# A change to a kernel

A Trainium2 kernel in raw Bass. Each change is traced through the code before it is run; then its result is given, and at the end why.

## The inputs

From the reference program:

~~~python
kernel_name = 'mk_adj_preln_d1_adj_256_38f256'
_drawn_inputs = setup_inputs
def setup_inputs(seed: int = 0):
    np.random.seed(seed)
    _w = jnp.asarray
    def _rec_inputs():
        import jax
        import jax.numpy as jnp
        _gk = jax.random.key(seed)
        x = -0.0005207 + 1.001 * jax.random.normal(jax.random.fold_in(_gk, 1), (8192, 256), jnp.float32)
        _w = (1.0 + jnp.arange(8192, dtype=jnp.float32)) ** -0.5
        _w = _w / _w.mean()
        _pij = jnp.clip(0.000488281 * _w[:, None] * _w[None, :], 0.0, 1.0)
        _a = jax.random.uniform(jax.random.fold_in(_gk, 2), (8192, 8192)) < _pij
        _a = jnp.logical_or(_a, jnp.eye(8192, dtype=bool))
        _af = _a.astype(jnp.float32)
        adj = _af
        return x, adj
    x, adj = _rec_inputs()
    def _L0_gnn_setup():
        import jax, jax.numpy as jnp
        import numpy as np
        N = 8192
        F = 256
        NEG_INF = -9000000000000000.0
        ALPHA = 0.2
        THRESH = 1e-06
        key = jax.random.key(seed)
        k1, k2, k3, k4 = jax.random.split(key, 4)
        x = jax.random.normal(k1, (N, F), jnp.float32)
        h0 = jax.random.normal(k2, (N, F), jnp.float32)
        limit = float(np.sqrt(6.0 / (2 * F + 1)) * 1.414)
        a = jax.random.uniform(k3, (2 * F, 1), jnp.float32, -limit, limit)
        temp = jnp.zeros((5,), jnp.float32)
        adj = jax.random.bernoulli(k4, 0.005, (N, N)).astype(jnp.float32)
        adj = jnp.maximum(adj, jnp.eye(N, dtype=jnp.float32))
        return {'x': x, 'h0': h0, 'a': a, 'temp': temp, 'adj': adj, 'l': 1}
    _L0_gnn_all = _L0_gnn_setup()
    _L0_gnn_in = {k: v for k, v in _L0_gnn_all.items() if k in ('h0', 'a', 'temp', )}
    del _L0_gnn_all
    return {
        "x": x,
        "adj": adj,
        "L0_gnn_h0": _L0_gnn_in["h0"],
        "L0_gnn_a": _L0_gnn_in["a"],
        "L0_gnn_temp": _L0_gnn_in["temp"],
    }
def setup_inputs(seed=0):
    import zlib
    import numpy as np
    out = dict(_drawn_inputs(seed))
    spreads = {'L0_gnn_temp': (0.0, 0.8)}
    factors = {}
    for name, (base, spread) in spreads.items():
        noise = np.random.default_rng([zlib.crc32(name.encode()), seed]).standard_normal(out[name].shape)
        drawn = base * np.exp(spread * noise) if base else spread * noise
        out[name] = jnp.asarray(drawn.astype(out[name].dtype))
    for name, factor in factors.items():
        out[name] = (out[name] * factor).astype(out[name].dtype)
    return out
~~~

## The kernel

This version passes the check below. Parts that the changes do not touch are left out, as marked.

~~~python
import concourse.bass as bass
from concourse import mybir
from contextlib import ExitStack
fp32 = mybir.dt.float32
i32 = mybir.dt.int32
bf16 = mybir.dt.bfloat16
ALU = mybir.AluOpType
ACT = mybir.ActivationFunctionType
AX = mybir.AxisListType
def adj_preln_kernel(nc, x, adj, h0, a, temp, out):
    N, F = x.shape
    P = 128
    NT = N // P
# ... lines 14 to 16 left out
    HALF = N // 2
    NG = NT // GT
    NS = NT - 1
    CW = 1024
    CB = CW // P
    CP = N // CW // 2
# ... lines 23 to 25 left out
    HEAD = 8
    KG = 4
    KC0 = KR + 2
    RING = 4
    FW = 512
    NB = N // FW
    EMPTY = float(-2 ** (NB + 8))
    J0 = float(127 * FW - 1)
    OUT = float(2 * N)
# ... lines 35 to 41 left out
    with ctx:
# ... lines 43 to 48 left out
        haug_d = nc.dram_tensor("haug_d", (N, AUG), fp32).ap()
        feat_d = nc.dram_tensor("feat_d", (N, F), fp32).ap()
        f2_d = nc.dram_tensor("f2_d", (NT, P), fp32).ap()
        dense_d = nc.dram_tensor("dense_d", (N, F), fp32).ap()
        pt_d = nc.dram_tensor("pt_d", (NT, P, N), fp32).ap()
        sc_d = nc.dram_tensor("sc_d", (P, N), fp32).ap()
# ... lines 55 to 63 left out
        INVZ = sb("INVZ", [P, NT])
# ... lines 65 to 81 left out
        ZQ = sb("ZQ", [P, NT, 2])
        CTL = sb("CTL", [1, NT, 2], i32)
        ARR = sb("ARR", [1, NT], i32)
        kcc = sb("kcc", [1, 2])
        FLG = sb("FLG", [1, NT])
        LIST = sb("LIST", [1, NT], i32)
        COUNT = sb("COUNT", [1, 1], i32)
        R = sb("R", [P, 6 * CW + 2 * CB * AUG + AUG])
        W2 = sb("W2", [P, 2, N])
        X = R[:, 0:2 * GT * F].rearrange("p (u b f) -> p u b f", u=2, b=GT)
        HO = 2 * GT * F
        H = R[:, HO:HO + 2 * GT * AUG].rearrange("p (u b f) -> p u b f", u=2, b=GT)
# ... lines 94 to 101 left out
        F2B = W2[:, 1, :]
# ... lines 103 to 106 left out
        RINGS = [(R[:] if v < 2 else W2F)[:, (v % 2) * KF:(v % 2 + 1) * KF].rearrange("p (k f) -> p k f", k=KS1) for v in range(RING)]
        XR, H0R, FR, OR = (W2F[:, 2 * KF + i * RING * F:2 * KF + (i + 1) * RING * F].rearrange("p (v f) -> p v f", v=RING) for i in range(4))
        RWR = W2F[:, 2 * KF + 4 * RING * F:2 * KF + 4 * RING * F + RING * P].rearrange("p (v e) -> p v e", v=RING)
        TR = W2F[:, 2 * KF + 4 * RING * F + RING * P:2 * KF + 4 * RING * F + RING * P + 2 * F].rearrange("p (u f) -> p u f", u=2)
        SG = sb("SG", [P, 2, N], bf16)
# ... lines 112 to 157 left out
        IDT = sb("IDT", [P, RING], i32)
        IDR = sb("IDR", [P, RING, KR], i32)
        WSR = sb("WSR", [P, RING, KR])
# ... lines 161 to 183 left out
        ksm = sb("ksm", [1, 8])
        back = sb("back", [1, NT])
        ONE_R = sb("ONE_R", [1, NT])
        lkey = sb("lkey", [1, 3, NT])
# ... lines 188 to 208 left out
        class Steps:
            def __init__(self, eng, s, base, per):
                self.eng, self.s, self.base, self.per, self.k = eng, s, base, per, 0
            def mark(self, ins):
                self.k += 1
                ins.then_inc(self.s, 1)
            def need(self):
                self.eng.wait_ge(self.s, self.base + self.k)
            def __call__(self, ins):
                self.mark(ins)
                self.need()
            def end(self):
                assert self.k == self.per, self.k
# ... lines 222 to 238 left out
        f2_stored = sem("f2_stored")
# ... lines 240 to 244 left out
        f2b_loaded = sem("f2b_loaded")
        sg_ready = [[sem(f"sg_ready{u}{h}") for h in range(2)] for u in range(2)]
# ... lines 247 to 253 left out
        def at_least(eng, s, v):
            if not (isinstance(v, int) and v <= 0):
# ... lines 256 to 258 left out
        def signs(act, t, q, u, h):
            act.wait_ge(adj_loaded[u][h], 16 * q + 16)
            nc.scalar.activation(SG[:, u, half(h)], W2[:, u, half(h)], ACT.Sign, scale=2.0 ** 100,
                                 bias=ABOVE[:], accum_out=DEG[:, u, h:h + 1]).then_inc(sg_ready[u][h], 1)
            if h == 0:
                nc.scalar.mul(SDG[:, u], ident[:], DROP[:, bass.ds(t + 1, 1)]).then_inc(self_ready, 1)
        def fold(pe, t, q, u, b0, b1):
# ... lines 266 to 268 left out
            for b in range(b0, b1):
                if b % (NB // 2) == 0:
                    pe.wait_ge(sg_ready[u][b // (NB // 2)], q + 1)
# ... lines 272 to 278 left out
        def prepare_sync(sp):
            sp.dma_start(SELF[:], adj.rearrange("a b -> (a b)")[0:N * N:N + 1].rearrange("(t p) -> p t", p=P), allow_slow_non_contiguous=True).then_inc(diag_loaded, 16)
            sp.dma_start(a_row[:], a.rearrange("f one -> one f").broadcast_to([P, 2 * F])).then_inc(consts_loaded, 16)
            sp.dma_start(temp_b[:], temp.rearrange("(one k) -> one k", one=1).broadcast_to([P, 5])).then_inc(consts_loaded, 16)
# ... lines 283 to 293 left out
        def prepare_gpsimd(pool):
# ... lines 295 to 301 left out
            nc.gpsimd.memset(ONE_R[:], 1.0)
# ... lines 303 to 310 left out
            nc.gpsimd.memset(FLG[:, 0:1], 0.0)
            nc.gpsimd.memset(CTL[:, 0], 1)
# ... lines 313 to 321 left out
            nc.gpsimd.iota(OFFS[:].rearrange("one (g s) -> one g s", s=FW // P), pattern=[[0, NT * P // FW], [-P, FW // P]], base=FW - P, channel_multiplier=0).then_inc(tri_set, 1)
# ... lines 323 to 325 left out
            nc.gpsimd.memset(SLOTW[:, KC - 1:KC], float(2 - KC))
            nc.gpsimd.affine_select(out=TRI[:], in_=TRI[:], compare_op=ALU.is_gt, fill=0.0, base=0,
                                    pattern=[[1, P]], channel_multiplier=-1)
            nc.gpsimd.iota(back[:], pattern=[[-1, NT]], base=NT, channel_multiplier=0, allow_small_or_imprecise_dtypes=True)
# ... lines 330 to 371 left out
        def prepare_vector(dve):
            step = Steps(dve, prep_step, 0, 4 + 10 * NG)
# ... lines 374 to 386 left out
            def norm(g):
                u = g % 2
                dve.wait_ge(sqrt_made, g + 1)
                step(nc.vector.reciprocal(sm[:, u, 2], sm[:, u, 1]))
                step(nc.vector.tensor_tensor(sm[:, u, 3], sm[:, u, 2], sm[:, u, 0], ALU.mult))
                step(nc.vector.tensor_tensor(sm[:, u, 2], sm[:, u, 3], sm[:, u, 1], ALU.add))
                step(nc.vector.reciprocal(sm[:, u, 3], sm[:, u, 2]))
# ... lines 394 to 396 left out
            def dots(g, b0, b1):
# ... lines 398 to 400 left out
                else:
                    step.need()
                for b in range(b0, b1):
                    for k, (col, w) in enumerate(((COL_F1, a_row[:, 0:F]), (COL_F2, a_row[:, F:2 * F]))):
                        ins = nc.vector.scalar_tensor_tensor(jnk[:, 2 * (b - b0) + k], H[:, u, b, 0:F], 1.0, w, ALU.mult, ALU.mult,
                                                             accum_out=H[:, u, b, col:col + 1])
# ... lines 407 to 415 left out
            for b in range(NB):
                nc.vector.tensor_scalar_mul(FOLD[:, b], ident[:], float(2 ** (b + 8)))
# ... lines 418 to 423 left out
            step(nc.vector.reciprocal(coe[:], one_m[:]))
# ... lines 425 to 427 left out
            for g in range(NG):
# ... lines 429 to 434 left out
                if g == 0:
                    own = Steps(dve, self_step, 0, 2)
                    dve.wait_ge(diag_loaded, 16)
                    own(nc.vector.tensor_scalar(SELF[:], SELF[:], 0.0, None, ALU.is_gt))
                    own(nc.vector.tensor_scalar(SELF2[:], SELF[:], 2 * NEG, -NEG, ALU.mult, ALU.add))
                    nc.vector.tensor_tensor(DROP[:], DROP[:], SELF[:], ALU.mult).then_inc(drop_set, 1)
                    own.end()
            step.end()
            dve.wait_ge(h_done[1], NG // 2)
            step = Steps(dve, self_step, 2, 4)
# ... lines 445 to 448 left out
            step(nc.vector.tensor_scalar(SELF2[:], SELF[:], 2.0, float(-N), ALU.mult, ALU.add))
            step.end()
# ... lines 451 to 471 left out
        NCH = N // FW
# ... lines 473 to 496 left out
        s1_step = sem("s1_step")
        s2_step = sem("s2_step")
        s3_step = sem("s3_step")
        def turns(eng, body, head, stop, last, between=None):
            for t in range(head):
                body(t, t // 2, t % 2, lambda l: 0 <= t - l < NS)
# ... lines 503 to 507 left out
            for t in range(stop, last):
                body(t, t // 2, t % 2, lambda l: 0 <= t - l < NS)
        def earlier(t, q, u, l):
            return t - l, q - (l + 1 - u) // 2, (u + l) % 2
        def slots_of(eng, t):
            return eng.value_load(CTL[0:1, bass.ds(t, 1), 0:1].rearrange("a b c -> a (b c)"), min_val=1, max_val=KS1)
        def arrival_of(eng, t):
            return eng.value_load(CTL[0:1, bass.ds(t, 1), 1:2].rearrange("a b c -> a (b c)"), min_val=16, max_val=16 * KS1 * NT)
        def gather_slots(pool, t, g, ids, table, w, arrived, **limit):
            slots = slots_of(pool, t)
            def one(k):
# ... lines 519 to 522 left out
            def some(k):
                for i in range(k, k + KG):
                    one(i)
# ... lines 526 to 541 left out
                        if i == k:
                            do(i)
                        else:
                            with eng.If(slots > i + 1):
                                do(i)
                    if k + KG < KR:
                        some(k + KG)
            some(KG)
        def diagonals(act, t, u, weights, begun, done):
            slots = slots_of(act, t)
            def one(k):
                nc.scalar.mul(DG[:, u, k], ident[:], weights[:, k:k + 1])
            first_slots(act, slots, one)
            act.drain().then_inc(begun, 1)
            other_slots(act, slots, one)
            act.drain().then_inc(done, 1)
        def first_products(pe, slots, u, g):
            nc.tensor.matmul(ACCS[u], ZB[:], COLS[:, 0:F], start=True, stop=False)
            first_slots(pe, slots, lambda k: nc.tensor.matmul(ACCS[u], DG[:, u, k], g[:, k, 0:F], start=False, stop=False))
        def other_products(pe, slots, u, g, rw, done):
            other_slots(pe, slots, lambda k: nc.tensor.matmul(ACCS[u], DG[:, u, k], g[:, k, 0:F], start=False, stop=False))
            nc.tensor.matmul(ACCS[u], rw, g[:, KR, 0:F], start=False, stop=True).then_inc(done, 1)
        with nc.Block() as block:
            @block.sync
# ... lines 566 to 576 stand in the diff
                            sp.wait_ge(prod_ready, 3)
                        else:
                            at_least(sp, feat_made, ts - 1)
                        sp.dma_start(HTS[:, us], haug_d[bass.ds(ts * P + P, P), :]).then_inc(own_h_loaded[us], 16)
                    if 0 <= t < NT if isinstance(t, int) else True:
                        at_least(sp, turned0, t - 1)
                        sp.dma_start(SCB[:, u], sc_d[:, bass.ds(t * P, P)]).then_inc(scb_loaded[u], 16)
                    if 0 <= t - 3 < NT if isinstance(t, int) else True:
                        sp.wait_ge(ptb_ready, t - 2)
                        sp.dma_start(pt_d[0, :, bass.ds(t * P - 3 * P, P)], PTB[:, 1 - u]).then_inc(ptb_kept[1 - u], 16)
                    if live(4):
                        ts, qs, us = earlier(t, q, u, 4)
                        sp.wait_ge(feat_made, ts + 1)
                        sp.dma_start(feat_d[bass.ds(ts * P + P, P), :], FTS[:, us]).then_inc(feat_kept[us], 16)
                    if live(-4):
                        for h in range(2):
                            sp.wait_ge(sg_ready[u][h], q + 2)
                            sp.dma_start(W2[:, u, half(h)], adj[bass.ds(t * P + 5 * P, P), half(h)]).then_inc(adj_loaded[u][h], 16)
                sp.wait_ge(f2_copied, 1)
                sp.dma_start(f2_d, f2t[:]).then_inc(f2_stored, 16)
                for w in range(2):
                    sp.sem_inc(ptb_kept[w], 16)
                sp.wait_ge(f2_stored, 16)
                f2_row = f2_d.rearrange("t p -> (t p)").rearrange("(one n) -> one n", one=1)
# ... lines 601 to 612 left out
                for h in range(2):
                    sp.wait_ge(sg_ready[0][h], 1)
# ... lines 615 to 618 left out
                for h in range(2):
                    sp.wait_ge(sg_ready[1][h], 1)
# ... lines 621 to 624 left out
                turns(sp, body, 4, NS - 5, NS + 4)
                sp.wait_ge(feat0_made, 1)
                sp.dma_start(feat_d[0:P, :], FTS[:, 1]).then_inc(feat0_kept, 16)
                for u in range(2):
                    sp.wait_ge(feat_kept[u], 16 * ((NS + 1 - u) // 2))
# ... lines 630 to 632 left out
            def _(act):
                prepare_scalar(act)
                def weights(t, q, u):
                    act.wait_ge(top_ready, t + 1)
                    nc.scalar.activation(WS[:, u], SCR[:, u], ACT.Exp, bias=msm[:, u, 1:2],
                                         accum_out=msm[:, u, 2:3]).then_inc(w_made, 1)
                    act.wait_ge(w_made, t + 1)
                    nc.scalar.activation(WQ[:], WS[:, u], ACT.Square, accum_out=msm[:, u, 3:4])
# ... lines 641 to 646 left out
                    nc.scalar.copy(ZQ[:, bass.ds(t + 1, 1)].rearrange("p a k -> p (a k)"), msm[:, u, 2:4]).then_inc(lists_kept, 1)
# ... lines 648 to 652 left out
                def weigh0(j, n, w):
                    act.wait_ge(scb_loaded[w], 16 * n + 16)
                    nc.scalar.activation(SCB[:, w], SCB[:, w], ACT.Exp, bias=M0[:, 17:18], accum_out=ZB0[:, bass.ds(j, 1)]).then_inc(sq0_made, 1)
                    act.wait_ge(sq0_made, 2 * j + 1)
                    nc.scalar.activation(SQB, SCB[:, w], ACT.Square, accum_out=QB0[:, bass.ds(j, 1)]).then_inc(sq0_made, 1)
# ... lines 658 to 686 left out
                with act.Fori(1, NS // 2 - 1) as q:
                    for u in range(2):
                        body(2 * q + u, q, u, True)
                first_half(NS - 3, NS // 2 - 1, 0)
                signs(act, NS - 1, NS // 2, 0, 1)
                with act.Fori(NS // 2 - 1, NS // 2 + 1) as q:
                    for u in range(2):
                        body(2 * q + u, q, u, False)
                body(NS + 1, NS // 2 + 1, 0, False)
                keep0(NT - 1, NT // 2 - 1, 1)
            @block.gpsimd
            def _(pool):
                prepare_gpsimd(pool)
                def body(t, q, u, live):
                    pool.wait_ge(ctl_ready, t + 1)
                    pool.wait_ge(prod_ready, t + 1)
                    gather_slots(pool, t + 1, G[:, u], IDS[:, u], haug_d, AUG, gathered[u], bounds_check=N - 1, oob_is_err=False)
                    pool.wait_ge(tail_ready, t + 1)
                    pool.sem_inc(tail_begun, 1)
                    gather_tail(pool, G[:, u], IDT[:, u:u + 1], haug_d, AUG, gathered[u], bounds_check=N - 1, oob_is_err=False)
                turns(pool, body, 0, NS - 1, NS)
            @block.tensor
            def _(pe):
# ... lines 710 to 762 left out
                pe.sem_inc(prod_ready, 2)
                for u in range(2):
                    pe.wait_ge(h_done[u], NG // 2)
                nc.tensor.transpose(BUILD[0][0:NT, 0:P], F2[:], ident[:]).then_inc(f2_turned, 1)
                nc.tensor.matmul(ACC0, ZB[:], COLS[:, 0:F], start=True, stop=False)
                pe.wait_ge(f2_copied, 1)
                build(0, 1)
                edges(0, 0)
                build(1, NCH // 2)
                fold(pe, 1, 0, 1, 0, NB)
                build(NCH // 2, NCH // 2 + 2)
                edges(1, 1)
                build(NCH // 2 + 2, NCH)
                fold(pe, 2, 1, 0, 0, NB)
                fold(pe, 3, 1, 1, 0, NB // 2)
                with pe.Fori(1, NS // 2 - 1) as q:
                    for u in range(2):
                        body(2 * q + u, q, u, lambda l: True)
                for t in range(NS - 3, NS + 3):
                    body(t, t // 2, t % 2, lambda l: 0 <= t - l < NS)
                nc.tensor.matmul(ACC0, ZB[:], COLS[:, 0:F], start=False, stop=True).then_inc(acc0_ready, 1)
            @block.vector
            def _(dve):
                prepare_vector(dve)
# ... lines 787 to 792 stand in the diff
                    tc, qc, uc = earlier(t, q, u, 3)
                    kk = K if isinstance(t, int) and t < HEAD else KL
                    per = 29 + 4 * (kk > 16)
                    A_ = Steps(dve, s1_step, t * 33 if kk > 16 else t * 29 + 4 * HEAD, per)
                    B_, C_ = (Steps(dve, s_, t_ * n_, n_) for s_, t_, n_ in ((s2_step, tb, 4), (s3_step, tc, 7)))
                    m, s = msm[:, ub], msm[:, uc]
                    col = bass.ds(t + 1, 1)
                    cb, cc = bass.ds(tb + 1, 1), bass.ds(tc + 1, 1)
                    deg, want, n, neq, n_all, D, pre, left, end = (cnt[:, i:i + 1] for i in range(9))
                    invz, q_z, coef = (s[:, i:i + 1] for i in range(4, 7))
                    ke, kb = KE[:, u:u + 1], KE[:, ub:ub + 1]
                    scr = SCR[:, ub, 0:K]
                    if on:
                        dve.wait_ge(folded, t + 1)
                        tt(deg, DEG[:, u, 0:1], DEG[:, u, 1:2], ALU.add).then_inc(deg_taken, 1)
                    if on:
                        A_.mark(mx(FOUND[:, 0:8], KP[u]))
                    if on_b:
                        dve.wait_ge(gathered[ub], arrival_of(dve, tb + 1))
                        ts(M24[:], IOTAK, kb, G[:, ub, KR, COL_F2:COL_F2 + 1], ALU.is_equal, ALU.mult)
                        tt(U[:], G[:, ub, 0:KR, COL_F2], MASKD[:, ub], ALU.mult).then_inc(parts_ready, 1)
                    if on:
                        A_.need()
                        dve.wait_ge(deg_taken, t + 1)
                        ts(want, deg, SELF2[:, col], HOLD[:, col], ALU.subtract, ALU.max)
                        swap(KB[:, 0], FOUND[:, 0:8], KP[u], EMPTY).then_inc(keys_taken[u], 1)
# ... lines 819 to 829 stand in the diff
                            A_.mark(swap(KB[:, 1], FOUND[:, 8:16], KB[:, 0], EMPTY))
                            A_.need()
# ... lines 832 to 837 stand in the diff
                            A_.need()
                    if on:
                        A_.mark(nc.vector.tensor_copy(KI[:, 0:kk], FOUND[:, 0:kk]))
# ... lines 841 to 846 stand in the diff
                        A_.mark(ts(KS[:, 0:kk], KI[:, 0:kk], 9, None, ALU.arith_shift_right))
# ... lines 848 to 853 stand in the diff
                    if on:
                        A_.need()
                        ts(NCODE[:, 0:kk], KS[:, 0:kk], -1.0, -2.0 ** (NB - 1), ALU.mult, ALU.add)
                        A_.mark(ts(CODES[:, 0:kk], KS[:, 0:kk], 2.0 ** (NB - 1), None, ALU.add))
# ... lines 858 to 872 stand in the diff
                    if on_c:
                        C_.need()
                        C_.mark(stt(coef, SW[:, cc], invz, coef, ALU.mult, ALU.add))
                    if on:
                        A_.need()
                        A_.mark(ts(E9[:, 0:2 * kk], BITS[:, 0:2 * kk].bitcast(i32), 23, 9,
                                   ALU.logical_shift_right, ALU.logical_shift_left))
                    if on:
                        A_.need()
                        tt(TWO[:, 0:kk], E9[:, kk:2 * kk], E9[:, 0:kk], ALU.is_lt)
                        A_.mark(tt(JK[:, 0, 0:2 * kk].rearrange("p (e k) -> p e k", e=2), E9[:, 0:2 * kk].rearrange("p (e k) -> p e k", e=2),
                                   CI[:, 0:kk].rearrange("p (e k) -> p e k", e=1).broadcast_to([P, 2, kk]), ALU.add))
                    if on:
                        A_.need()
                        A_.mark(tt(JK[:, 0, kk:2 * kk], JK[:, 0, kk:2 * kk], TWO[:, 0:kk], ALU.mult))
                    if on:
                        A_.need()
                    if on_c:
                        C_.need()
                        dve.wait_ge(own_h_loaded[uc], 16 * qc + 16 + 16 * uc)
                        C_.mark(ts(T0[:], HTS[:, uc, 0:F], coef, None, ALU.mult))
                    if on:
                        A_.mark(mx(TOPR[:, 0:8], JK[:, 0, 0:2 * kk]))
                        A_.need()
                    if on_c:
                        C_.need()
                        dve.wait_ge(prod_ready, tc + 3)
                        C_.mark(stt(T0[:], ACCS[uc], invz, T0[:], ALU.mult, ALU.add))
                    if on_b:
                        dve.wait_ge(w_spread, tb + 1)
                        stt(JNKW[:], IOTAK, kb, SPW, ALU.is_equal, ALU.mult, accum_out=WE[:, cb]).then_inc(we_made, 1)
                    if on:
                        A_.mark(swap(JK[:, 1, 0:2 * kk], TOPR[:, 0:8], JK[:, 0, 0:2 * kk], 0.0))
                        A_.need()
                    if on_c:
                        C_.need()
                        at_least(dve, feat_kept[uc], 16 * qc)
                        C_.mark(ts(FTS[:, uc], T0[:], -THRESH, THRESH, ALU.max, ALU.min))
                    if on:
                        A_.mark(mx(TOPR[:, 8:16], JK[:, 1, 0:2 * kk]))
                        A_.need()
                    if on_c:
                        C_.need()
                        tt(FTS[:, uc], T0[:], FTS[:, uc], ALU.subtract).then_inc(feat_made, 1)
                    if on:
                        if kk > 16:
                            A_.mark(swap(JK[:, 0], TOPR[:, 8:16], JK[:, 1], 0.0))
                            A_.need()
                        if kk > 16:
                            A_(mx(TOPR[:, 16:24], JK[:, 0]))
                        A_(ts(TOP[:], TOPR[:], J0, 0.0, ALU.subtract, ALU.max))
                        A_(stt(VAL[:], TOP[:], 0.0, ONES_K[:], ALU.is_gt, ALU.mult, accum_out=n))
                        A_(stt(neq, n, 2.0, want, ALU.mult, ALU.not_equal))
                        A_.mark(stt(n_all, neq, DENSE, n, ALU.mult, ALU.add))
                        A_.mark(stt(ED[:, 0:K], TOP[:], 1.0 + OUT, VAL[:], ALU.subtract, ALU.mult))
                        A_.need()
                        ts(RC[:], NEGD[:], n_all, 0.0, ALU.add, ALU.max).then_inc(counts_ready, 1)
                        ts(PENM[:, u], VAL[:], 2 * NEG, -NEG, ALU.mult, ALU.add)
                        if on_b:
                            dve.wait_ge(lists_kept, tb + 1)
                        ts(IDS[:, u], ED[:, 0:KR], OUT, None, ALU.add)
                        dve.wait_ge(sums_made, t + 1)
                        A_(stt(JNKD[:], SUMS[:, 0:KC], float(P), SLOTW[:], ALU.is_gt, ALU.mult, accum_out=D))
                        A_.mark(ts(CTL[0:1, col, 0], D[0:1], 1.0, None, ALU.add))
                        A_.mark(stt(JNKP[:, 0:KC - 1], IOTAE[:, 0:KC - 1], D, SUMS[:, KC + 1:2 * KC], ALU.is_equal, ALU.mult, accum_out=pre))
                        ts(FLG[0:1, col], SUMS[0:1, KC - 1:KC], float(P), None, ALU.is_gt)
                        A_.mark(ts(left, n_all, D, 0.0, ALU.subtract, ALU.max))
                        A_.need()
                        dve.sem_inc(ctl_ready, 1)
                        A_.mark(ts(AGE[:], IOTAE[:], pre, None, ALU.is_ge))
                        A_.mark(tt(end, pre, left, ALU.add))
                        A_.mark(tt(ED[:, K + 1:K + 2], pre, D, ALU.subtract))
                        A_.need()
                        stt(RE[:, u], IOTAE[:], end, AGE[:], ALU.is_lt, ALU.mult).then_inc(edges_ready, 1)
                        A_.mark(stt(kcc[:, u:u + 1], D[0:1], 1.0, kcc[:, u:u + 1], ALU.add, ALU.add))
                        ts(MASKD[:, u], IOTAE[:, 0:KR], D, None, ALU.is_lt)
                        A_.need()
                        ts(CTL[0:1, col, 1], kcc[:, u:u + 1], 16.0, None, ALU.mult)
                        dve.wait_ge(spread, t + 1)
                        A_.mark(ts(ke, SPR[:, K + 1:K + 2], -1.0, PIDX[:], ALU.mult, ALU.add))
                        A_.mark(ts(ROWE[:, col], SPR[:, K:K + 1], 0.0, None, ALU.add))
                        A_.need()
                        A_(stt(JNKV[:], IOTAK, ke, SPR[:, 0:K], ALU.is_equal, ALU.mult, accum_out=VE[:]))
                        ts(IDT[:, u:u + 1], VE[:], OUT, None, ALU.add).then_inc(tail_ready, 1)
                        if on_b:
                            dve.wait_ge(rw_ready, tb + 1)
                        ts(RT[:, u], IOTA1[:], ROWE[:, col], None, ALU.is_equal)
                        A_.end()
                    if on_b:
                        B_.end()
                    if on_c:
                        C_.end()
                top0 = Steps(dve, self_step, 6, 2)
                def leak0(c0, c1):
                    for c in range(c0, c1):
                        dve.wait_ge(sc_made, c + 1)
                        stt(SC0[c % NSC], SC0[c % NSC], ALPHA, SC0[c % NSC], ALU.mult, ALU.max).then_inc(sc_leaky, 1)
                        dve.wait_ge(sc_leaky, 2 * c + 1)
                        nc.vector.reduce_max(M0[:, c:c + 1], SC0[c % NSC], AX.X).then_inc(sc_leaky, 1)
                    if c1 == NCH:
                        dve.wait_ge(sc_leaky, 2 * NCH)
                        top0(nc.vector.reduce_max(M0[:, 16:17], M0[:, 0:NCH], AX.X))
                        top0.mark(nc.vector.tensor_scalar_mul(M0[:, 17:18], M0[:, 16:17], -1.0))
                        top0.need()
                        dve.sem_inc(top0_ready, 1)
                for t in range(HEAD):
                    body(t, t // 2, t % 2, lambda l: 0 <= t - l < NS)
                    if t < 2:
                        leak0(t * NCH // 2, (t + 1) * NCH // 2)
                nc.vector.memset(TOPR[:, KL:K], 0.0)
                with dve.Fori(HEAD // 2, NS // 2) as q:
                    for u in range(2):
# ... lines 985 to 1016 stand in the diff
        sgn_ready = sem("sgn_ready")
        lr_ready = sem("lr_ready")
        a_free = sem("a_free")
        hb_loaded = [sem(f"hb_loaded{u}") for u in range(2)]
        mm_done = [sem(f"mm_done{u}") for u in range(2)]
        sc_ready = sem("sc_ready")
        att_step = sem("att_step")
        max_ready = sem("max_ready")
        max_parts = sem("max_parts")
        pc_ready = sem("pc_ready")
        sq_done = sem("sq_done")
        tp_done = [sem(f"tp_done{u}") for u in range(2)]
        pt_ready = [sem(f"pt_ready{u}") for u in range(2)]
        pt_stored = [sem(f"pt_stored{u}") for u in range(2)]
        pt_free = [sem(f"pt_free{u}") for u in range(2)]
        acc_ready = sem("acc_ready")
        acc_free = sem("acc_free")
        d_step = sem("d_step")
        feat_ready = sem("feat_ready")
        feat_stored = sem("feat_stored")
        feat_free = sem("feat_free")
        haug_c = haug_d.rearrange("(c b p) f -> c p b f", b=CB, p=P)
        feat_c = feat_d.rearrange("(c b p) f -> c p b f", b=CB, p=P)
        def rows_of(dram, d, w):
            return dram[bass.ds(d * P, P), 0:w]
        def each_dense(eng, body):
            count = eng.value_load(COUNT[0:1, 0:1], min_val=0, max_val=NT - 1)
            with eng.If(count > 0):
                with eng.Fori(0, count) as n:
                    body(n)
            with eng.Else():
                eng.nop()
        def tile_of(eng, n):
            return eng.value_load(LIST[0:1, bass.ds(n, 1)], min_val=0, max_val=NT - 1)
        SGD = SG[:, 0, 0:2 * CW].rearrange("p (u c) -> p u c", u=2)
        SQJ = SG[:, 1, 0:2 * CW].rearrange("p (u c) -> p u c", u=2)
        def chunk(buf, c2, u):
            return buf[:, bass.ds((2 * c2 + u) * CW, CW)]
        def ahead(eng, n, begin, end):
            begin(0, 0)
            with eng.Fori(0, CP - 1) as c2:
                begin(c2, 1)
                end(c2, 0)
                begin(c2 + 1, 0)
                end(c2, 1)
            begin(CP - 1, 1)
            end(CP - 1, 0)
            end(CP - 1, 1)
        with nc.Block() as block:
            @block.sync
            def _(sp):
# ... lines 1068 to 1073 stand in the diff
                    sp.dma_start(HT, haug_d[bass.ds(d * P, P), :]).then_inc(ht_loaded, 16)
                    with sp.Fori(0, CP) as c2:
                        for u in range(2):
                            sp.wait_ge(mm_done[u], n * CP + c2 + 1)
                            sp.dma_start(HB[:, u], haug_c[bass.ds(2 * c2 + u, 1)].rearrange("c p b f -> (c p) b f")).then_inc(hb_loaded[u], 16)
# ... lines 1079 to 1085 stand in the diff
                    for c2 in range(CP):
                        for u in range(2):
                            act.wait_ge(att_step, 2 * (n * CP + c2) + u + 1)
                            act.wait_ge(a_loaded, 2 * CP * (16 * n + 16))
                            nc.scalar.activation(SGD[:, u], chunk(A, c2, u), ACT.Sign, scale=2.0 ** 100, bias=ABOVE[:]).then_inc(sgn_ready, 1)
                    act.wait_ge(max_ready, n + 1)
                    def score(c2, u):
                        nc.scalar.activation(SC[:, u], chunk(A, c2, u), ACT.Identity, bias=F1[:, bass.ds(d, 1)]).then_inc(sc_ready, 1)
                    def weigh(c2, u):
                        cc = n * CP + c2
                        act.wait_ge(tp_done[u], cc + 1)
                        act.wait_ge(lr_ready, 2 * cc + u + 1)
                        nc.scalar.activation(PC[:, u], SC[:, u], ACT.Exp,
                                             bias=dsm[:, 1:2], accum_out=Zc[:, bass.ds(2 * c2 + u, 1)]).then_inc(pc_ready, 1)
                        act.wait_ge(pc_ready, 2 * cc + u + 1)
                        nc.scalar.activation(SQJ[:, u], PC[:, u], ACT.Square,
                                             accum_out=Qc[:, bass.ds(2 * c2 + u, 1)]).then_inc(sq_done, 1)
                    ahead(act, n, score, weigh)
                    act.drain().then_inc(a_free, 1)
# ... lines 1105 to 1111 stand in the diff
                    dve.sem_inc(pt_ready[u], 1)
                dve.sem_inc(acc_free, 1)
                dve.sem_inc(feat_free, 1)
                def body(n):
                    d = tile_of(dve, n)
# ... lines 1117 to 1122 stand in the diff
                            nc.vector.reduce_max(Mc[:, bass.ds(2 * c2 + u, 1)], chunk(A, c2, u), AX.X)
                    dve.drain().then_inc(max_parts, 1)
                    dve.wait_ge(max_parts, n + 1)
                    step = Steps(dve, d_step, n * 13, 13)
                    step(nc.vector.reduce_max(dsm[:, 10:11], Mc[:], AX.X))
                    step(nc.vector.tensor_scalar(dsm[:, 11:12], F1[:, bass.ds(d, 1)], dsm[:, 10:11], None, ALU.add))
                    step(nc.vector.scalar_tensor_tensor(dsm[:, 0:1], dsm[:, 11:12], ALPHA, dsm[:, 11:12], ALU.mult, ALU.max))
                    nc.vector.tensor_scalar_mul(dsm[:, 1:2], dsm[:, 0:1], -1.0).then_inc(max_ready, 1)
                    def leak(c2, u):
                        dve.wait_ge(sc_ready, 2 * (n * CP + c2) + u + 1)
                        nc.vector.scalar_tensor_tensor(SC[:, u], SC[:, u], ALPHA, SC[:, u], ALU.mult, ALU.max).then_inc(lr_ready, 1)
                    def turned(c2, u):
                        cc = n * CP + c2
                        dve.wait_ge(pt_free[u], cc + 1)
                        dve.wait_ge(tp_done[u], cc + 2)
                        nc.vector.tensor_copy(PT[:, u], TP[u][:]).then_inc(pt_ready[u], 1)
                    ahead(dve, n, leak, turned)
                    dve.wait_ge(sq_done, (n + 1) * 2 * CP)
                    step(nc.vector.reduce_sum(dsm[:, 2:3], Zc[:], AX.X))
                    step(nc.vector.reciprocal(dsm[:, 3:4], dsm[:, 2:3]))
                    step(nc.vector.reduce_sum(dsm[:, 4:5], Qc[:], AX.X))
                    step(nc.vector.tensor_tensor(dsm[:, 5:6], dsm[:, 4:5], dsm[:, 3:4], ALU.mult))
                    step(nc.vector.scalar_tensor_tensor(dsm[:, 6:7], dsm[:, 5:6], 0.5, dsm[:, 3:4], ALU.mult, ALU.mult))
                    nc.vector.tensor_copy(INVZ[:, bass.ds(d, 1)], dsm[:, 3:4])
# ... lines 1147 to 1153 left out
                    step.end()
# ... lines 1155 to 1198 left out
        def out_steps(step, acc, xr, fr, h0r, invz, rows, s, t, o, products=None):
# ... lines 1200 to 1213 left out
        OWN = 2 * KF + 4 * RING * F + RING * P + 2 * F
        PTR = W2F[:, OWN:OWN + RING * P].rearrange("p (v e) -> p v e", v=RING)
        TD, OD0 = (W2F[:, OWN + RING * P + i * F:OWN + RING * P + (i + 1) * F] for i in range(2))
# ... lines 1217 to 1227 left out
        t2_loaded = [sem(f"t2_loaded{v}") for v in range(RING)]
        staged = sem("staged")
        gathered2 = [sem(f"gathered2{v}") for v in range(RING)]
# ... lines 1231 to 1238 left out
        out_kept = [sem(f"out_kept{v}") for v in range(RING)]
        S0A, S1A = SELF, SELF2
        def ring_turns(eng, body, rounds, lag):
            for t in range(RING * rounds):
                body(t, 0, t, lambda l: 0 <= t - l < NT)
            with eng.Fori(rounds, NT // RING) as r:
                for v in range(RING):
                    body(RING * r + v, r, v, lambda l: True)
            for t in range(NT, NT + lag):
                body(t, t // RING, t % RING, lambda l: 0 <= t - l < NT)
        def ring_earlier(t, r, v, l):
            return t - l, r - (l + RING - 1 - v) // RING, (v - l) % RING
        with nc.Block() as block:
            @block.sync
            def _(sp):
                def body(t, r, v, live):
                    if live(0):
                        sp.wait_ge(out_made, t - 3 + RING)
# ... lines 1257 to 1260 left out
                    if live(3):
                        ts_, rs, vs = ring_earlier(t, r, v, 3)
                        if isinstance(ts_, int) and ts_ == 0:
                            sp.sem_inc(out_kept[vs], 16)
                        else:
                            sp.wait_ge(out_made, ts_ + 1 + RING)
# ... lines 1267 to 1293 left out
                for v in range(RING):
                    sp.wait_ge(out_kept[v], 16 * (NT // RING))
                each_dense(sp, place)
            @block.scalar
            def _(act):
                def body(t, r, v, live):
                    act.wait_ge(staged, t + 1)
                    act.wait_ge(prod2_ready, t - 1 + RING)
# ... lines 1302 to 1311 left out
            def _(pe):
                def body(t, r, v, live):
# ... lines 1314 to 1317 left out
                    pe.wait_ge(out_made, t - 1 + RING)
                    pe.wait_ge(gathered2[v], pe.value_load(ARR[0:1, bass.ds(t, 1)], min_val=16, max_val=16 * KS1 * NT))
# ... lines 1320 to 1335 left out
                pe.sem_inc(prod2_ready, RING)
# ... lines 1337 to 1341 left out
            def _(dve):
                def coefs():
                    step = Steps(dve, s4_step, 0, 5)
# ... lines 1345 to 1347 left out
                    step(nc.vector.scalar_tensor_tensor(S1A[:], S1A[:], coe[:, 1:2], INVZ[:], ALU.add, ALU.mult))
                    step(nc.vector.tensor_tensor(SW[:], S1A[:], SW[:], ALU.mult))
                    step(nc.vector.tensor_tensor(S0A[:], S0A[:], SW[:], ALU.add))
                    step.end()
                def stage(t, v):
                    dve.wait_ge(prod2_ready, t - 3 + RING)
                    nc.vector.tensor_scalar(RWR[:, v], IOTA1[:], ROWE[:, bass.ds(t, 1)], WE[:, bass.ds(t, 1)], ALU.is_equal, ALU.mult)
                    nc.vector.tensor_scalar(IDR[:, v], IDX[:, bass.ds(t, 1)].rearrange("p a k -> p (a k)"), float(N - 1), None, ALU.min)
                    nc.vector.tensor_scalar(IDT[:, v:v + 1], JT[:, bass.ds(t, 1)], float(N - 1), None, ALU.min)
                    nc.vector.tensor_copy(WSR[:, v], WGT[:, bass.ds(t, 1)].rearrange("p a k -> p (a k)")).then_inc(staged, 1)
                def finish(t, r, v):
                    step = Steps(dve, s4_step, t * 2 + 5, 2)
                    first = isinstance(t, int) and t == 0
# ... lines 1361 to 1365 left out
                    dve.wait_ge(prod2_ready, t + 1 + RING)
                    step.need()
# ... lines 1368 to 1371 left out
                    step.end()
                def body(t, r, v, live):
                    if live(0):
                        stage(t, v)
                    if isinstance(t, int) and t == 1:
                        coefs()
                    if isinstance(t, int) and t == 3:
# ... lines 1379 to 1381 left out
                def dense(n):
                    d = tile_of(dve, n)
                    step = Steps(dve, e_step, n * 7, 7)
                    nc.vector.tensor_copy(dsm[:, 3:4], INVZ[:, bass.ds(d, 1)])
# ... lines 1386 to 1392 left out
                    step.end()
                dve.sem_inc(acc2_free, 1)
                dve.sem_inc(out_made, RING)
# ... lines 1396 to 1417 left out
~~~

## The check

Each version is built for the chip and then run in the instruction-level simulator with its race detector on. The run must end, and the outputs must be finite and agree with the reference within bounds. A version can fail by a data race, a semaphore race, a deadlock, NaN or inf, wrong values, a read of memory that it has not written, or a refusal by the build. The simulator fills memory that was never written with NaN and refuses most reads of bytes that still belong to an earlier tile.

## Change 1, to the kernel above

~~~diff
--- before.py
+++ after.py
@@ -566,11 +566,6 @@
             def _(sp):
                 prepare_sync(sp)
                 def body(t, q, u, live):
-                    if isinstance(t, int) and t == NS - 2:
-                        for h in range(2):
-                            sp.wait_ge(sg_ready[1][h], NS // 2)
-                        sp.wait_ge(f2_stored, 16)
-                        sp.dma_start(F2B, f2_d.rearrange("t p -> (t p)").rearrange("(one n) -> one n", one=1).broadcast_to([P, N])).then_inc(f2b_loaded, 16)
                     if live(2):
                         ts, qs, us = earlier(t, q, u, 2)
                         if isinstance(ts, int) and ts == 1:
@@ -787,6 +782,50 @@
                 IOTAK = IOTAE[:, 0:K]
                 ts, tt, stt = nc.vector.tensor_scalar, nc.vector.tensor_tensor, nc.vector.scalar_tensor_tensor
                 mx, swap = nc.vector.max, nc.vector.match_replace
+                L_ = Steps(dve, s1_step, NS * 29 + 4 * HEAD, 10 + 2 * (NT // 8))
+                def arrivals(i):
+                    if i == 0:
+                        L_.mark(ts(lkey[:, 0], CTL[:, :, 0], 16.0, None, ALU.mult))
+                    elif i <= 4:
+                        w, a_, b_ = RING << (i - 1), 1 - i % 2, i % 2
+                        L_.need()
+                        nc.vector.tensor_copy(lkey[:, b_, 0:w], lkey[:, a_, 0:w])
+                        L_.mark(tt(lkey[:, b_, w:], lkey[:, a_, w:], lkey[:, a_, 0:NT - w], ALU.add))
+                    else:
+                        L_.need()
+                        L_.mark(nc.vector.tensor_copy(ARR[:], lkey[:, 0]))
+                def flagged(i):
+                    if i == 0:
+                        L_.need()
+                        L_.mark(stt(lkey[:, 0], FLG[:], 0.0, ONE_R[:], ALU.is_gt, ALU.mult, accum_out=ksm[:, 3:4]))
+                    else:
+                        L_.need()
+                        nc.vector.tensor_copy(COUNT[:], ksm[:, 3:4])
+                        L_.mark(tt(lkey[:, 1], lkey[:, 0], back[:], ALU.mult))
+                def pick(i):
+                    a_, b_ = 1 - i % 2, i % 2
+                    L_.need()
+                    L_.mark(mx(lkey[:, 2, 8 * i:8 * i + 8], lkey[:, a_]))
+                    L_.need()
+                    L_.mark(swap(lkey[:, b_], lkey[:, 2, 8 * i:8 * i + 8], lkey[:, a_], 0.0))
+                def listed(i):
+                    if i == 0:
+                        L_.need()
+                        L_.mark(ts(lkey[:, 0], lkey[:, 2], -1.0, float(NT), ALU.mult, ALU.add))
+                    else:
+                        L_.need()
+                        L_.mark(ts(LIST[:], lkey[:, 0], float(NT - 1), None, ALU.min))
+                def aside(t, i):
+                    if isinstance(t, int) and t >= NS:
+                        i += 8 * (t - NS)
+                        if i < 6:
+                            arrivals(i)
+                        elif i < 8:
+                            flagged(i - 6)
+                        elif i < 16:
+                            pick(i - 8)
+                        elif i < 18:
+                            listed(i - 16)
                 def body(t, q, u, live):
                     on, on_b, on_c = (live(l) for l in (0, 2, 3))
                     tb, qb, ub = earlier(t, q, u, 2)
@@ -819,11 +858,13 @@
                         dve.wait_ge(keys_taken[u], q + 1)
                     if on_b:
                         ts(SCR[:, ub, K:K + 1], SSELF[:, cb], 0.0, None, ALU.add)
+                    aside(t, 0)
                     if on:
                         A_.mark(mx(FOUND[:, 8:16], KB[:, 0]))
                     if on_b:
                         dve.wait_ge(moved, tb + 1)
                         B_.mark(ts(scr, MOV[:, 0:K], F1[:, cb], None, ALU.add))
+                    aside(t, 1)
                     if on:
                         A_.need()
                         if kk > 16:
@@ -832,6 +873,7 @@
                     if on_b:
                         B_.need()
                         B_.mark(stt(scr, scr, ALPHA, scr, ALU.mult, ALU.max))
+                    aside(t, 2)
                     if on:
                         if kk > 16:
                             A_.mark(mx(FOUND[:, 16:24], KB[:, 1]))
@@ -841,6 +883,7 @@
                     if on_b:
                         B_.need()
                         B_.mark(tt(scr, scr, PENM[:, ub], ALU.min))
+                    aside(t, 3)
                     if on:
                         A_.need()
                         ts(CI[:, 0:kk], KI[:, 0:kk], FW - 1, None, ALU.bitwise_and)
@@ -848,6 +891,7 @@
                     if on_b:
                         B_.need()
                         B_.mark(nc.vector.reduce_max(m[:, 0:1], SCR[:, ub], AX.X))
+                    aside(t, 4)
                     if on_c:
                         dve.wait_ge(sums_ready, tc + 1)
                         C_.mark(nc.vector.reciprocal(invz, s[:, 2:3]))
@@ -858,15 +902,18 @@
                     if on_b:
                         B_.need()
                         nc.vector.tensor_scalar_mul(m[:, 1:2], m[:, 0:1], -1.0).then_inc(top_ready, 1)
+                    aside(t, 5)
                     if on_c:
                         C_.need()
                         C_.mark(stt(q_z, s[:, 3:4], invz, invz, ALU.mult, ALU.mult))
+                    aside(t, 6)
                     if on:
                         A_.need()
                         A_.mark(tt(CODES[:, kk:2 * kk], CODES[:, 0:kk], NCODE[:, 0:kk], ALU.bitwise_and))
                     if on_c:
                         C_.need()
                         C_.mark(stt(coef, q_z, -0.5, one_m[:, 2:3], ALU.mult, ALU.add))
+                    aside(t, 7)
                     if on:
                         A_.need()
                         A_.mark(nc.vector.tensor_copy(BITS[:, 0:2 * kk], CODES[:, 0:2 * kk]))
@@ -985,32 +1032,19 @@
                         body(2 * q + u, q, u, lambda l: True)
                 for t in range(NS - 1, NS + 3):
                     body(t, t // 2, t % 2, lambda l: 0 <= t - l < NS)
-                step = Steps(dve, s3_step, NS * 7, 11 + 2 * (NT // 8) + NT // RING)
+                L_.end()
+                step = Steps(dve, s3_step, NS * 7, 8)
                 dve.wait_ge(lists_kept, NS)
                 dve.wait_ge(sq0_made, 2 * NT)
                 step.mark(nc.vector.reduce_sum(ZQ[:, 0, 0:1], ZB0[:], AX.X))
                 step(nc.vector.reduce_sum(ZQ[:, 0, 1:2], QB0[:], AX.X))
                 nc.vector.reciprocal(INVZ[:], ZQ[:, :, 0])
-                step(ts(lkey[:, 1], CTL[:, :, 0], 16.0, None, ALU.mult))
                 step(tt(ROWS[:], ZQ[:, :, 1], INVZ[:], ALU.mult))
                 step(nc.vector.scalar_tensor_tensor(ROWS[:], ROWS[:], 0.5, INVZ[:], ALU.mult, ALU.mult))
                 dve.wait_ge(ht0_loaded, 16)
                 dve.wait_ge(acc0_ready, 1)
                 dve.wait_ge(feat_kept[1], 16 * (NS // 2))
                 feat_steps(step, ACC0, HT0, INVZ[:, 0:1], ROWS[:, 0:1], M0[:, 0:1], T0[:], FTS[:, 1]).then_inc(feat0_made, 1)
-                for r in range(1, NT // RING):
-                    step(tt(lkey[:, 1, RING * r:RING * r + RING], lkey[:, 1, RING * r:RING * r + RING],
-                            lkey[:, 1, RING * (r - 1):RING * r], ALU.add))
-                nc.vector.tensor_copy(ARR[:], lkey[:, 1])
-                step(stt(lkey[:, 0], FLG[:], 0.0, ONE_R[:], ALU.is_gt, ALU.mult, accum_out=ksm[:, 3:4]))
-                nc.vector.tensor_copy(COUNT[:], ksm[:, 3:4])
-                step(tt(lkey[:, 1], lkey[:, 0], back[:], ALU.mult))
-                for i in range(NT // 8):
-                    a_, b_ = 1 - i % 2, i % 2
-                    step(mx(lkey[:, 2, 8 * i:8 * i + 8], lkey[:, a_]))
-                    step(swap(lkey[:, b_], lkey[:, 2, 8 * i:8 * i + 8], lkey[:, a_], 0.0))
-                step(ts(lkey[:, 0], lkey[:, 2], -1.0, float(NT), ALU.mult, ALU.add))
-                ts(LIST[:], lkey[:, 0], float(NT - 1), None, ALU.min)
                 step.end()
         a_loaded = sem("a_loaded")
         ht_loaded = sem("ht_loaded")
@@ -1068,6 +1102,7 @@
                 def body(n):
                     d = tile_of(sp, n)
                     sp.wait_ge(a_free, n + 1)
+                    sp.dma_start(F2B, f2_d.rearrange("t p -> (t p)").rearrange("(one n) -> one n", one=1).broadcast_to([P, N])).then_inc(f2b_loaded, 16)
                     for c in range(2 * CP):
                         sp.dma_start(A[:, c * CW:(c + 1) * CW], adj[bass.ds(d * P, P), c * CW:(c + 1) * CW]).then_inc(a_loaded, 16)
                     sp.wait_ge(feat_free, n + 1)
@@ -1079,7 +1114,6 @@
                 each_dense(sp, body)
             @block.scalar
             def _(act):
-                act.wait_ge(f2b_loaded, 16)
                 act.sem_inc(a_free, 1)
                 def body(n):
                     d = tile_of(act, n)
@@ -1105,7 +1139,6 @@
                 each_dense(act, body)
             @block.vector
             def _(dve):
-                dve.wait_ge(f2b_loaded, 16)
                 for u in range(2):
                     dve.sem_inc(att_step, 1)
                     dve.sem_inc(pt_free[u], 1)
@@ -1117,6 +1150,7 @@
                     with dve.Fori(0, CP) as c2:
                         for u in range(2):
                             cc = n * CP + c2
+                            dve.wait_ge(f2b_loaded, 16 * n + 16)
                             dve.wait_ge(sgn_ready, 2 * cc + u + 1)
                             nc.vector.scalar_tensor_tensor(chunk(A, c2, u), SGD[:, u], NEG, chunk(F2B, c2, u), ALU.mult, ALU.min).then_inc(att_step, 1)
                             dve.wait_ge(att_step, 2 * cc + u + 3)
~~~

### Trace

1. Hunks in order.
 - Sync body of the first block: the `t == NS - 2` branch goes, with two `sg_ready[1][h]` waits, a `f2_stored` wait and the F2B load that raises `f2b_loaded`.
 - Vector: `L_` on `s1_step`, plus `arrivals`, `flagged`, `pick`, `listed`, `aside`; they touch lkey, CTL, ARR, FLG, ONE_R, ksm, COUNT, back, LIST.
 - Body: eight `aside(t, i)` calls.
 - Vector tail: `L_.end()`, `step` resized from 43 to 8, and the `ts(lkey[:, 1], ...)` step and the whole list computation removed.
 - Dense block: sync loads F2B in every round; the one-time `f2b_loaded` waits of scalar and vector go; vector waits for `16 * n + 16` inside the chunk loop.

2. Sizes: N = 8192, P = 128, NT = 64, NS = 63, RING = 4. `turns`-like tail on vector is `for t in range(NS - 1, NS + 3)`, so t = 62, 63, 64, 65. In `aside`, t = 63 gives i = 0..7, t = 64 gives 8..15, t = 65 gives 16..23. Thus arrivals 0..5, flagged 0..1, pick 0..7, listed 0..1 each run once. A register t, and t = 62, do nothing.

3. Does `L_.end()` assert? Marks: arrivals 1 + 4 + 1 = 6, flagged 2, pick 8 x 2 = 16, listed 2; total 26. `per` is 10 + 2 * 8 = 26. It agrees.

4. Does the base of `L_` match s1_step? A_ uses 33 steps for t < 8 and 29 after: 8 * 33 + 55 * 29 = 264 + 1595 = 1859. `NS * 29 + 4 * HEAD` = 1827 + 32 = 1859. At t >= 63 `on` is False, so A_ adds nothing to the semaphore while L_ runs. The thresholds are exact.

5. Is the arrival scan right? i = 0 writes lkey[0] from CTL times 16. Then w = 4, 8, 16, 32, going 0 to 1, 1 to 0, 0 to 1, 1 to 0. Doubling over 16 rounds at stride 4 needs exactly these four. The result sits in lkey[:, 0], which is what `tensor_copy(ARR[:], lkey[:, 0])` reads. For position 8, after w = 4 it holds c8 + c4, after w = 8 it adds c0: the same sum as the old serial loop. Each i from 1 to 4 begins with `L_.need()` and writes the other row, so no input is overlapped. The copy of the low part is unmarked but precedes a marked instruction on the strict FIFO vector queue, the arrangement also used for NCODE and CODES.

6. Does `arrivals(0)`, with no `need`, read CTL too early? The last CTL slot write is `A_.mark(ts(CTL[0:1, col, 0], ...))` at t = 62. Later in that body the `A_(stt(JNKV[:], ...))` call waits for a higher count. FLG is written before further marked and awaited steps as well. Both are settled. The memsets of column 0 come from gpsimd's preparation, whose signal lines are partly left out; the reader is still later than 62 turns of gathers.

7. flagged: 0 writes lkey[0] and ksm; 1 needs that, copies COUNT, writes lkey[1]. pick 0 has a_ = 1, b_ = 0 and reads lkey[1]; mx is awaited before swap, and swap before the next mx. pick 7 ends in lkey[1]. listed 0 reads lkey[2], all 64 entries filled, and listed 1 reads lkey[0] after a need. Values are those of the old code. All operands are one-partition SBUF tiles, legal for the vector engine.

8. Vector tail: does `step` of 8 fit? Old fixed parts: 2 reduces, 1 lkey, 2 ROWS, 15 ring sums, 1 + 1 flag steps, 16 picks, 1 list = 39; the old size 11 + 16 + 16 = 43 leaves 4 for `feat_steps`. New: 2 + 2 + 4 = 8. The count holds.

9. The removed step also carried a wait. Old order was:
 `nc.vector.reciprocal(INVZ[:], ZQ[:, :, 0])` (unmarked),
 `step(ts(lkey[:, 1], ...))`, which marks and waits,
 `step(tt(ROWS[:], ZQ[:, :, 1], INVZ[:], ALU.mult))`.
 The completion of the lkey step, coming after the reciprocal on the vector queue, covered the INVZ write. New order puts the `tt` immediately behind the reciprocal. What orders the read of INVZ? The last wait before the `tt` is the one of the second reduce_sum, at base + 2, before the reciprocal was issued. The `step(...)` around the `tt` increments and waits only after the `tt` itself. `L_.end()` is an assertion only and stands earlier. No semaphore covers the write.

10. Is a same-engine read after write safe on vector anyway? The Trainium skill, in the VectorE page's part on the DRAIN, says the pipeline flush does not make it safe: with no semaphore and no intervening vector operation, a tail of the previous output reads stale. INVZ is [128, 64], and `tt` streams the same 64 columns right behind its writer. The intervening operation, the former lkey step, is exactly what vanished. The printed code otherwise puts a wait or a drain between each such pair, for example the awaited ROWS `tt` followed by the `scalar_tensor_tensor`. This is an unordered write and read of INVZ bytes, on every run, with no condition on data.

11. Remaining: dense block. Could the F2B load of round n+1 overwrite data still read? Sync waits there for `a_free` n + 2, raised by scalar after its drain in round n; scalar had waited `max_ready`, which follows the vector `max_parts` drain after all chunk reads of F2B. Ordered. The vector wait `f2b_loaded` 16 * n + 16 has one DMA per round in flight, so no mixed increments. With n = 0, W2's first-block readers lie behind the end of the block, and `f2_stored` was already waited for by sync before its row reads. If COUNT is 0, nobody waits for the load. No deadlock appears.

12. Removing the sync branch drops its waits along with the load they guarded; sync then goes on to `feat0_made` as before. Signs for the last tile need no F2B. Nothing hangs.

13. Weighing: counts, scan, list and the moved F2B load hold up. The fault is the lost wait between the INVZ reciprocal and the ROWS multiply. It lies on the straight path, so the race detector should report it before any output is compared. Stale values would be a consequence only on silicon. The forecast is a data race on INVZ.

Verdict before the run: it fails with a data race (chance of passing: 5 in 100).

### Result

The version failed with a data race.

~~~text
RaceCondition: Single-core race (core 0)
READ(INVZ) without proper synchronization with prior op WRITE(INVZ) which is DVE instruction #4280, but this READ is only synchronized with DVE instructions through #4279.
Prior Instruction I-5221 : DVE Reciprocal wait:S[s3_step]>=443 out=[dt.float32@INVZ_set:[[64, 128], [1, 64]]] in=[dt.float32@ZQ_set:[[128, 128], [2, 64]]] 
Current Instruction I-5222 : DVE TensorTensor out=[dt.float32@ROWS_set:[[64, 128], [1, 64]]] in=[dt.float32@ZQ_set+1:[[128, 128], [2, 64]], dt.float32@INVZ_set:[[64, 128], [1, 64]]] op=AluOpType.mult  update:S[s3_step]++1
~~~

## Trying a fix

Step 9 of the trace found this: the unmarked INVZ `reciprocal` is DVE #4280, I-5221, issued after the wait `s3_step>=443` (441 + 2). The ROWS `tt`, I-5222, is ordered only through #4279. The reciprocal needs its own awaited step, raising `per` to 9.

~~~diff
--- before.py
+++ after.py
@@ -1034,10 +1034,10 @@
                     body(t, t // 2, t % 2, lambda l: 0 <= t - l < NS)
                 L_.end()
-                step = Steps(dve, s3_step, NS * 7, 8)
+                step = Steps(dve, s3_step, NS * 7, 9)
                 dve.wait_ge(lists_kept, NS)
                 dve.wait_ge(sq0_made, 2 * NT)
                 step.mark(nc.vector.reduce_sum(ZQ[:, 0, 0:1], ZB0[:], AX.X))
                 step(nc.vector.reduce_sum(ZQ[:, 0, 1:2], QB0[:], AX.X))
-                nc.vector.reciprocal(INVZ[:], ZQ[:, :, 0])
+                step(nc.vector.reciprocal(INVZ[:], ZQ[:, :, 0]))
                 step(tt(ROWS[:], ZQ[:, :, 1], INVZ[:], ALU.mult))
                 step(nc.vector.scalar_tensor_tensor(ROWS[:], ROWS[:], 0.5, INVZ[:], ALU.mult, ALU.mult))
~~~

The `step` call makes the reciprocal raise `s3_step` to 444 and waits for that before the ROWS `tt` reads INVZ. Two reduces, the reciprocal, two ROWS steps and four from `feat_steps` make 9, so `step.end()` holds. The list work keeps its 26 marks and its waits. What remains is a second fault hidden behind this one, above all in the moved F2B load or in left-out users of W2 and `s3_step`; the printed chains look ordered. Chance of passing: 88 in 100.

The patched version passed the check.

The run passes, so giving the reciprocal its own awaited step and size 9 ends the race; the patched version was not run on a chip. The patch cures the fault and gives up no part of the change: the tail only waits once more, where the moved `lkey` step used to wait. The forecast's "four from `feat_steps`" is inferred from the old total of 43, since that body is left out. The printed tail shows no other place to mend.

## Why change 1 failed

The rule comes from the VectorE page of the Trainium skill: the DRAIN does not make a read after a write on the same engine safe, and a semaphore between the two does. Before the change, the awaited `lkey` step behind the reciprocal covered its write. That page measured stale reads on trn2 for consecutive vector operations without a semaphore or an intervening operation: in a `[P,1]` statistic used as a scalar operand, and in a copy of the tail of a tile just written. A chip may therefore be exposed here too, but this pair, which reads the whole tile from its first column, was not run there.

The trace in hindsight. The forecast before the run was right, and step 9 decided it. Recounted: 26 marks for `L_`, base 1859 for `s1_step`, and 39 + 4 = 43 against 2 + 2 + 4 = 8, which the patch makes 9. The 4 marks that step 8 infers for `feat_steps` are borne out by the patched build, since `step.end()` asserts the total of 9. Step 6 leans on left-out signals for column 0 of CTL. The patched version keeps the new scan, the `aside` calls and the F2B load per round, so the check accepted the whole with them in it, as steps 3 to 8 and 11 expected. No run tested these parts alone, and the check settles nothing about them on the chip.

To carry over. When a change moves or removes an awaited vector step, look at the unmarked vector write before it and ask whether that step's wait was what ordered the write with its next reader.
